# A change to a kernel

A Trainium2 kernel in Tile. Each change is traced through the code before it is run; then its result is given, and at the end why.

## The kernel

This version passes the check below.

~~~python
from contextlib import ExitStack
import concourse.bass as bass
import concourse.tile as tile
from concourse import mybir
from concourse.bass import ts
from concourse.masks import make_identity
from concourse._compat import with_exitstack
F32 = mybir.dt.float32
FR = mybir.dt.float32r
BF = mybir.dt.bfloat16
I32 = mybir.dt.int32
AF = mybir.ActivationFunctionType
ALU = mybir.AluOpType
AX = mybir.AxisListType
PSUM = bass.MemoryType.PSUM
TB = 384
@with_exitstack
def xattn_moe_kernel(
    ctx: ExitStack,
    tc: tile.TileContext,
    x: bass.AP,
    context: bass.AP,
    w_q: bass.AP,
    w_k: bass.AP,
    w_v: bass.AP,
    w_o: bass.AP,
    b_o: bass.AP,
    gate: bass.AP,
    W1: bass.AP,
    b1: bass.AP,
    W2: bass.AP,
    b2: bass.AP,
    out: bass.AP,
):
    nc = tc.nc
    P = 128
    B, S, D = x.shape
    C = context.shape[2]
    INNER = w_q.shape[1]
    DH = 64
    E, _, H = W1.shape
    G = 4
    NG = B // G
    T = G * S
    ND = D // P
    CB = C - P
    NI = INNER // P
    NH = H // P
    SCALE = DH ** -0.5
    EPS = 1e-5
    NTOK = B * S
    AHEAD = 4 * TB
    REG = NTOK - 2 * T + AHEAD
    NB = (2 * NTOK + E * (TB - 1)) // TB
    NBU = 2 * NTOK // TB + E // 2
    NBA = 7
    NT = TB // P
    assert NB % 2 == NBU % 2 and AHEAD >= 2 * T + TB
    RW = D + E + 1
    TOK = D + E
    keep = ctx.enter_context(tc.tile_pool(name="keep", bufs=1))
    slots = nc.dram_tensor("slots", (E * REG + TB, RW), F32, kind="Internal").ap()
    ident = keep.tile([P, P], F32, name="ident")
    make_identity(nc, ident)
    b1T = keep.tile([P, NH, E], F32, name="b1T")
    free = keep.tile([P, E], F32, name="free")
    for e in range(E):
        nc.gpsimd.memset(free[:, e : e + 1], float(e * REG))
    empty = keep.tile([P, NT, RW], F32, name="empty")
    nc.gpsimd.memset(empty, 0.0)
    def empties():
        emptyi = keep.tile([P, NT], I32, name="emptyi")
        nc.gpsimd.iota(emptyi, pattern=[[1, NT]], base=NTOK, channel_multiplier=NT)
        nc.vector.tensor_copy(empty[:, :, TOK], emptyi)
        nc.sync.dma_start(out=slots[E * REG :].rearrange("(p i) d -> p i d", i=NT), in_=empty)
        nc.sync.dma_start(out=out[NTOK:].rearrange("(p i) d -> p i d", i=NT), in_=empty[:, :, 0:D])
    small = ctx.enter_context(tc.tile_pool(name="small", bufs=2))
    rows = ctx.enter_context(tc.tile_pool(name="rows", bufs=1))
    order = keep.tile([P, G, E], F32, name="order")
    for e in range(E):
        nc.gpsimd.memset(order[:, :, e : e + 1], float(E - e))
    ones = keep.tile([P, P], BF, name="ones")
    nc.vector.memset(ones, 1.0)
    tri = keep.tile([P, P], BF, name="tri")
    nc.gpsimd.affine_select(
        out=tri, in_=ones, pattern=[[1, P]], compare_op=ALU.is_gt, fill=0.0, base=0, channel_multiplier=-1
    )
    toki = rows.tile([P, NG * G], I32, tag="nT", name="toki")
    nc.gpsimd.iota(toki, pattern=[[P, NG * G]], base=0, channel_multiplier=1)
    tok = keep.tile([P, NG * G], F32, name="tok")
    nc.vector.tensor_copy(tok, toki)
    half = keep.tile([P, G], F32, name="half")
    nc.gpsimd.memset(half, -0.5)
    QP = P // 4
    wg = keep.tile([P, ND, QP], F32, name="wg")
    nc.gpsimd.memset(wg, 0.0)
    def layernorm(xs, dst, name):
        mv = small.tile([P, G, 2], F32, tag="mv", name=f"mv_{name}")
        for t in range(G):
            st = small.tile([P, 6], F32, tag="st", name=f"st_{name}_{t}")
            nc.vector.bn_stats(st, xs[:, t, :])
            nc.vector.bn_aggr(mv[:, t, :], st)
        rs = small.tile([P, G], F32, tag="rs", name=f"rs_{name}")
        nc.vector.tensor_scalar(rs, mv[:, :, 1], EPS, None, ALU.add)
        nc.gpsimd.tensor_tensor(rs, rs, half, ALU.pow)
        for t in range(G):
            last = nc.vector.tensor_scalar(
                dst[:, t, 0:D], xs[:, t, :], mv[:, t, 0:1], rs[:, t : t + 1], ALU.subtract, ALU.mult
            )
        return last
    def flat(p):
        return p.rearrange("p t s -> p (t s)")
    scaled = []
    def best(g, n, score):
        m = small.tile([P, G], F32, tag="m", name=f"m{n}_{g}")
        nc.vector.tensor_reduce(m, score, AX.X, ALU.max)
        key = small.tile([P, G, E], F32, tag="key", name=f"key{n}_{g}")
        nc.vector.tensor_tensor(key, score, m.unsqueeze(2).to_broadcast([P, G, E]), ALU.is_equal)
        nc.vector.tensor_tensor(key, key, order, ALU.mult)
        km = small.tile([P, G], F32, tag="km", name=f"km{n}_{g}")
        nc.vector.tensor_reduce(km, key, AX.X, ALU.max)
        hot = small.tile([P, G, E], F32, tag=f"hot{n}", name=f"hot{n}_{g}")
        nc.vector.tensor_tensor(hot, key, km.unsqueeze(2).to_broadcast([P, G, E]), ALU.is_equal)
        return hot
    def dispatch(g, xs):
        row = rows.tile([P, G, RW], F32, tag="row", name=f"row_{g}")
        with tc.issue_after(layernorm(xs, row, f"f{g}").ins):
            nc.vector.tensor_copy(row[:, :, TOK], tok[:, ts(g, G)])
        nc.scalar.dma_start(
            out=out[g * T : (g + 1) * T].rearrange("(t p) d -> p t d", p=P), in_=xs
        )
        yield
        nT = rows.tile([P, ND, T], F32, tag="nT", name=f"nT_{g}")
        for c in range(ND):
            pt = ps_tr.tile([P, G, P], F32, tag="tr", name=f"np_{g}_{c}")
            for t in range(G):
                nc.tensor.transpose(pt[:, t, :], row[:, t, ts(c, P)], ident)
            (nc.scalar.copy if c == 0 else nc.vector.tensor_copy)(nT[:, c], flat(pt))
        yield
        pl = ps_mm.tile([P, T // 2], F32, tag="mm", name=f"pl_{g}")
        for h in range(2):
            for c in range(ND):
                nc.tensor.matmul(
                    pl[ts(2 * h + c, QP)], wg[:, c], nT[:, c, ts(h, T // 2)], start=True, stop=True
                )
        lg = nT[:, 0, 0 : T // 2]
        nc.scalar.copy(lg, pl)
        yield
        pg = ps_mm.tile([P, 2, P], F32, tag="mm", name=f"pg_{g}")
        for k in range(2):
            nc.tensor.transpose(pg[:, k], lg[:, ts(k, P)], ident)
        yield
        raw = small.tile([P, G, E], F32, tag="praw", name=f"praw_{g}")
        pgv = pg.rearrange("p k (h c e) -> p h k e c", h=2, c=ND)
        for h in range(2):
            nc.vector.tensor_reduce(raw[:, ts(h, 2)], pgv[:, h, :, 0:E], AX.X, ALU.add)
        m = small.tile([P, G], F32, tag="gm", name=f"gm_{g}")
        nc.vector.tensor_reduce(m, raw, AX.X, ALU.max)
        nc.vector.tensor_tensor(raw, raw, m.unsqueeze(2).to_broadcast([P, G, E]), ALU.subtract)
        nc.scalar.activation(raw, raw, AF.Exp)
        s = small.tile([P, G], F32, tag="gs", name=f"gs_{g}")
        nc.vector.tensor_reduce(s, raw, AX.X, ALU.add)
        nc.vector.reciprocal(s, s)
        nc.vector.tensor_tensor(raw, raw, s.unsqueeze(2).to_broadcast([P, G, E]), ALU.mult)
        hot1 = best(g, 1, raw)
        rest = small.tile([P, G, E], F32, tag="rest", name=f"rest_{g}")
        nc.vector.scalar_tensor_tensor(rest, hot1, -2.0, raw, ALU.mult, ALU.add)
        hot2 = best(g, 2, rest)
        both = small.tile([P, G + 1, E], BF, tag="both", name=f"both_{g}")
        nc.gpsimd.memset(both[:, G], 0.0)
        nc.vector.tensor_tensor(both[:, 0:G], hot1, hot2, ALU.add)
        for _ in range(2 if g == NG - 1 else 1):
            yield
        pr = ps_mm.tile([P, G + 1, E], F32, tag="mm", name=f"pr_{g}")
        nc.tensor.matmul(pr, tri, both, start=True, stop=False)
        for t in range(1, G + 1):
            last = t == G
            nc.tensor.matmul(pr[:, t:, :], ones, both[:, : G + 1 - t, :], start=False, stop=last)
        slot = small.tile([P, G, E], F32, tag="slot", name=f"slot_{g}")
        nc.vector.tensor_tensor(
            slot, pr[:, 0:G, :], free.unsqueeze(1).to_broadcast([P, G, E]), ALU.add
        )
        nc.vector.tensor_tensor(free, pr[:, G, :], free, ALU.add)
        nc.vector.tensor_tensor(raw, raw, both[:, 0:G], ALU.mult)
        nc.vector.tensor_reduce(s, raw, AX.X, ALU.add)
        nc.vector.tensor_scalar(s, s, 1e-12, None, ALU.max)
        nc.vector.reciprocal(s, s)
        nc.vector.tensor_tensor(
            row[:, :, D : D + E], raw, s.unsqueeze(2).to_broadcast([P, G, E]), ALU.mult
        )
        yield
        sel = small.tile([P, 2, G], F32, tag="sel", name=f"sel_{g}")
        for n, hot in ((0, hot1), (1, hot2)):
            nc.vector.tensor_tensor(hot, hot, slot, ALU.mult)
            nc.vector.tensor_reduce(sel[:, n, :], hot, AX.X, ALU.add)
        idx = small.tile([P, 2, G], I32, tag="idx", name=f"idx_{g}")
        nc.vector.tensor_copy(idx, sel)
        for k in range(2 * G):
            if k in (2, 5) or g == NG - 1:
                yield
            t, n = divmod(k, 2)
            with tc.issue_after(scaled[-1]):
                d = nc.gpsimd.indirect_dma_start(
                    out=slots,
                    out_offset=bass.IndirectOffsetOnAxis(ap=idx[:, n, t : t + 1], axis=0),
                    in_=row[:, t, :],
                    in_offset=None,
                )
            tc.add_to_no_dep_group("dispatch", d.ins)
            tc.declare_no_dep(d.ins, group="dispatch", reason="each token and choice has its own slot")
            if g >= NG - 2:
                tc.add_to_no_dep_group("last", d.ins)
    ps_mm = ctx.enter_context(tc.tile_pool(name="ps_mm", bufs=4, space=PSUM))
    ps_tr = ctx.enter_context(tc.tile_pool(name="ps_tr", bufs=2, space=PSUM))
    NK = -(-NTOK // TB)
    def numbered(meta, pattern, base, name):
        i = meta.tile([P] + [n for _, n in pattern], I32, tag="numbers", name=f"{name}i")
        nc.gpsimd.iota(i, pattern=pattern, base=base, channel_multiplier=0)
        f = meta.tile([P] + [n for _, n in pattern], F32, name=name)
        nc.vector.tensor_copy(f, i)
        return f
    def schedule(meta, n, count, begin, name):
        cum = meta.tile([P, E + 1], F32, name=f"cum{name}")
        nc.vector.memset(cum[:, 0:1], 0.0)
        nc.vector.tensor_copy(cum[:, 1:], count)
        for e in range(1, E):
            nc.vector.tensor_tensor(cum[:, e + 1 : e + 2], cum[:, e + 1 : e + 2], cum[:, e : e + 1], ALU.add)
        blk = numbered(meta, [[1, n], [0, E + 1]], 0, f"blk{name}")
        ge = meta.tile([P, n, E + 1], F32, name=f"ge{name}")
        nc.vector.tensor_tensor(ge, blk, cum.unsqueeze(1).to_broadcast([P, n, E + 1]), ALU.is_ge)
        hot = meta.tile([P, n, E], F32, name=f"hot{name}")
        nc.vector.tensor_tensor(hot, ge[:, :, 0:E], ge[:, :, 1:], ALU.subtract)
        shift = meta.tile([P, E], F32, name=f"shift{name}")
        nc.vector.scalar_tensor_tensor(shift, cum[:, 0:E], -float(TB), begin, ALU.mult, ALU.add)
        first = meta.tile([P, n, E], F32, name=f"first{name}")
        nc.vector.scalar_tensor_tensor(
            first, blk[:, :, 0:E], float(TB), shift.unsqueeze(1).to_broadcast([P, n, E]), ALU.mult, ALU.add
        )
        nc.vector.tensor_tensor(first, first, hot, ALU.mult)
        nos = meta.tile([P, 2, n], F32, name=f"nos{name}")
        nc.vector.tensor_reduce(nos[:, 0, :], first, AX.X, ALU.add)
        nc.vector.scalar_tensor_tensor(
            nos[:, 0, :], ge[:, :, E], float(E * REG), nos[:, 0, :], ALU.mult, ALU.add
        )
        nc.vector.tensor_reduce(nos[:, 1, :], ge[:, :, 1:E], AX.X, ALU.add)
        nosi = meta.tile([P, 2, n], I32, name=f"nosi{name}")
        nc.vector.tensor_copy(nosi, nos)
        return hot, nosi
    def multiples(meta, base, op, name):
        lim = numbered(meta, [[REG, E], [TB, NK]], base, f"lim{name}")
        nc.vector.tensor_tensor(lim, lim, free.unsqueeze(2).to_broadcast([P, E, NK]), op)
        count = meta.tile([P, E], F32, name=f"count{name}")
        nc.vector.tensor_reduce(count, lim, AX.X, ALU.add)
        return count
    plan = {}
    def prefill():
        freei = keep.tile([P, E], I32, name="freei")
        nc.vector.tensor_copy(freei, free)
        for e in range(E):
            r = nc.sync.value_load(freei[0:1, e : e + 1], min_val=e * REG, max_val=e * REG + NTOK - 2 * T)
            d = nc.sync.dma_start(
                out=slots[bass.ds(r, AHEAD), :].rearrange("(n p i) d -> p n (i d)", i=NT, p=P),
                in_=empty.rearrange("p i d -> p (i d)").unsqueeze(1).to_broadcast([P, AHEAD // TB, NT * RW]),
            )
            tc.add_to_no_dep_group("fill", d.ins)
            tc.declare_no_dep(d.ins, group="fill", reason="each expert has its own region")
    def rest(meta):
        done = meta.tile([P, E], F32, name="done")
        nc.vector.tensor_reduce(done, plan["A"][0].rearrange("p n e -> p e n"), AX.X, ALU.add)
        count = multiples(meta, 0, ALU.is_lt, "B")
        total = meta.tile([P, 1], F32, name="total")
        nc.vector.tensor_reduce(total, count, AX.X, ALU.add)
        plan["used"] = meta.tile([P, 1], I32, name="used")
        nc.vector.tensor_copy(plan["used"], total)
        nc.vector.tensor_tensor(count, count, done, ALU.subtract)
        begin = meta.tile([P, E], F32, name="begin")
        nc.vector.scalar_tensor_tensor(begin, done, float(TB), plan["start"], ALU.mult, ALU.add)
        plan["B"] = schedule(meta, NB - NBA, count, begin, "B")
    def of(b, what):
        hot, nosi = plan["A" if b < NBA else "B"]
        return (hot if what == "hot" else nosi), (b if b < NBA else b - NBA)
    behind = []
    def numbers(b):
        nosi, k = of(b, "nosi")
        r = nc.sync.value_load(nosi[0:1, 0, k : k + 1], min_val=0, max_val=E * REG)
        e = nc.sync.value_load(nosi[0:1, 1, k : k + 1], min_val=0, max_val=E - 1)
        return r, e
    def fetch(b):
        with tc.issue_after(behind[-1]) if behind else ExitStack():
            r, e = numbers(b)
        w1 = wpool.tile([P, ND, H], F32, tag="w1", name=f"w1_{b}")
        nc.sync.dma_start(
            out=w1,
            in_=W1[bass.ds(e, 1)].rearrange("o (c p) h -> p (o c) h", p=P),
        )
        xb = bpool.tile([P, NT, RW], F32, tag="xb", name=f"xb_{b}")
        d = nc.sync.dma_start(out=xb, in_=slots[bass.ds(r, TB), :].rearrange("(p i) d -> p i d", i=NT))
        if b < NBA:
            tc.declare_no_dep(d.ins, group="last", reason="full blocks end before the last groups' slots")
        behind.append(d.ins)
        return xb, w1, e
    def fetch_second(b, e):
        w2 = wpool.tile([P, NH, D], F32, tag="w2", name=f"w2_{b}")
        nc.sync.dma_start(
            out=w2,
            in_=W2[bass.ds(e, 1)].rearrange("o (c p) d -> p (o c) d", p=P),
        )
        bb = wpool.tile([P, D], F32, tag="bb", name=f"bb_{b}", bufs=3)
        nc.sync.dma_start(out=bb, in_=b2[bass.ds(e, 1)].rearrange("o d -> (o d)").partition_broadcast(P))
        return w2, bb
    def split(hi, lo, src):
        nc.scalar.copy(hi, src)
        nc.vector.tensor_tensor(lo, src, hi.bitcast(F32), ALU.subtract)
    def prepare_first(b, xb, w1):
        x_hi = bpool.tile([P, ND, TB], FR, tag="x_hi", name=f"bx_hi_{b}")
        x_lo = bpool.tile([P, ND, TB], FR, tag="x_lo", name=f"bx_lo_{b}")
        w_hi = wpool.tile([P, ND, H], FR, tag="w1_hi", name=f"w1_hi_{b}")
        w_lo = wpool.tile([P, ND, H], FR, tag="w1_lo", name=f"w1_lo_{b}")
        bias = bpool.tile([P, NH], F32, tag="bias", name=f"bias_{b}")
        gt = bpool.tile([P, NT], F32, tag="gt", bufs=4, name=f"gt_{b}")
        tk = bpool.tile([P, NT], I32, tag="tk", bufs=4, name=f"tk_{b}")
        def parts():
            for c in range(ND):
                pt = ps_tr.tile([P, TB], F32, tag="tr", name=f"bxp_{b}_{c}")
                for t in range(NT):
                    nc.tensor.transpose(pt[:, ts(t, P)], xb[:, t, ts(c, P)], ident)
                split(x_hi[:, c], x_lo[:, c], pt)
                split(w_hi[:, c], w_lo[:, c], w1[:, c])
                if c == 0:
                    hot, k = of(b, "hot")
                    bs = bpool.tile([P, NH, E], F32, tag="bs", name=f"bs_{b}")
                    nc.vector.tensor_tensor(
                        bs, b1T, hot[:, k].unsqueeze(1).to_broadcast([P, NH, E]), ALU.mult
                    )
                    nc.vector.tensor_reduce(bias, bs, AX.X, ALU.add)
                if c == 1:
                    hot, k = of(b, "hot")
                    gs = bpool.tile([P, NT, E], F32, tag="gs", name=f"gs_{b}")
                    nc.vector.tensor_tensor(
                        gs, xb[:, :, D : D + E], hot[:, k].unsqueeze(1).to_broadcast([P, NT, E]), ALU.mult
                    )
                    nc.vector.tensor_reduce(gt, gs, AX.X, ALU.add)
                    nc.vector.tensor_copy(tk, xb[:, :, TOK])
                yield
        return (x_hi, x_lo, w_hi, w_lo, bias), (gt, tk), parts()
    def prepare_second(b, w2):
        w_hi = wpool.tile([P, NH, D], FR, tag="w2_hi", name=f"w2_hi_{b}")
        w_lo = wpool.tile([P, NH, D], FR, tag="w2_lo", name=f"w2_lo_{b}")
        def parts():
            for c in range(ND):
                half = ts(c, NH // ND)
                split(w_hi[:, half], w_lo[:, half], w2[:, half])
                yield
        return (w_hi, w_lo), parts()
    def first_layer(b, n, x_hi, x_lo, w_hi, w_lo, bias):
        ph = ps_mm.tile([P, TB], F32, tag="mm", name=f"ph_{b}_{n}")
        for c in range(ND):
            terms = [(w_hi, x_hi), (w_hi, x_lo), (w_lo, x_hi)]
            for k, (w, a) in enumerate(terms):
                nc.tensor.matmul(
                    ph, w[:, c, ts(n, P)], a[:, c], start=(c + k == 0), stop=(c == ND - 1 and k == 2)
                )
        h = hp.tile([P, TB], F32, tag="h", name=f"h_{b}_{n}")
        nc.scalar.activation(h, ph, AF.Relu, bias=bias[:, n : n + 1])
        h_hi = hp.tile([P, TB], FR, tag=f"h_hi{n}", name=f"h_hi_{b}_{n}")
        nc.scalar.activation(h_hi, ph, AF.Relu, bias=bias[:, n : n + 1])
        h_lo = hp.tile([P, TB], FR, tag=f"h_lo{n}", name=f"h_lo_{b}_{n}")
        nc.vector.tensor_tensor(h_lo, h, h_hi.bitcast(F32), ALU.subtract)
        return h_hi, h_lo
    def second_layer(b, t, hs, bb, w_hi, w_lo, gt, tk):
        y = bpool.tile([P, D], F32, tag="y", name=f"y_{b}_{t}", bufs=3)
        pool, tag = (ps_y, "y") if t < 2 else (ps_mm, "mm")
        py = pool.tile([P, D], F32, tag=tag, name=f"py_{b}_{t}")
        for n in range(NH):
            h_hi, h_lo = hs[n]
            terms = [(h_hi, w_hi), (h_hi, w_lo), (h_lo, w_hi)]
            for k, (a, w) in enumerate(terms):
                nc.tensor.matmul(
                    py, a[:, ts(t, P)], w[:, n], start=(n + k == 0), stop=(n == NH - 1 and k == 2)
                )
        nc.vector.tensor_tensor(y, py, bb, ALU.add)
        nc.gpsimd.tensor_tensor(y, y, gt[:, t : t + 1].to_broadcast([P, D]), ALU.mult)
        d = nc.gpsimd.indirect_dma_start(
            out=out,
            out_offset=bass.IndirectOffsetOnAxis(ap=tk[:, t : t + 1], axis=0),
            in_=y,
            in_offset=None,
            compute_op=ALU.add,
        )
        tc.add_to_no_dep_group(f"combine{b}", d.ins)
        tc.declare_no_dep(d.ins, group=f"combine{b}", reason="an expert has a token once")
    def experts(begin, end):
        behind.clear()
        got = {b: fetch(b) for b in range(begin, begin + 2)}
        w2, bb = fetch_second(begin, got[begin][2])
        first, gated, parts = prepare_first(begin, *got[begin][:2])
        yield
        for _ in parts:
            yield
        pend = None
        for b in range(begin, end):
            got.pop(b)
            if b + 2 < end:
                got[b + 2] = fetch(b + 2)
            second, parts2 = prepare_second(b, w2)
            if b + 1 < end:
                following, gated2, parts = prepare_first(b + 1, *got[b + 1][:2])
            hs = []
            for n in range(NH):
                hs.append(first_layer(b, n, *first))
                next(parts if n < ND else parts2, None)
                if pend is not None and n > 0:
                    second_layer(pend[0], n - 1, *pend[1:])
                yield
            pend = (b, hs, bb) + second + gated
            if b + 1 < end:
                w2, bb = fetch_second(b + 1, got[b + 1][2])
            first, gated = following, gated2
        for t in range(NT):
            second_layer(pend[0], t, *pend[1:])
    with ExitStack() as ctx1:
        const = ctx1.enter_context(tc.tile_pool(name="const", bufs=1))
        xpool = ctx1.enter_context(tc.tile_pool(name="xpool", bufs=2))
        one = ctx1.enter_context(tc.tile_pool(name="one", bufs=1))
        two = ctx1.enter_context(tc.tile_pool(name="two", bufs=2))
        early = ctx1.enter_context(ExitStack())
        inputs = early.enter_context(tc.tile_pool(name="inputs", bufs=1, side="right"))
        inputs2 = early.enter_context(tc.tile_pool(name="inputs2", bufs=2, side="right"))
        ps_sc = early.enter_context(tc.tile_pool(name="ps_sc", bufs=1, space=PSUM))
        def load_x(g):
            xs = xpool.tile([P, G, D], F32, tag="x", name=f"x_{g}")
            nc.sync.dma_start(out=xs, in_=x[g * G : (g + 1) * G].rearrange("b p d -> p b d"))
            return xs
        def load_context(g):
            cs = inputs.tile([P, G, 2 * P], F32, tag="ctx", name=f"ctx_{g}")
            src = context[g * G : (g + 1) * G].rearrange("b p d -> p b d")
            nc.sync.dma_start(out=cs[:, :, 0:C], in_=src)
            nc.sync.dma_start(out=cs[:, :, C : C + CB], in_=src[:, :, P:C])
            return cs
        def halves(dst_hi, dst_lo, src, scale=1.0):
            nc.scalar.mul(dst_hi, src, scale)
            nc.vector.scalar_tensor_tensor(dst_lo, src, scale, dst_hi.bitcast(F32), ALU.mult, ALU.subtract)
        def weights(n, parts, scale=1.0):
            hi = inputs.tile([P, 2, INNER], FR, name=f"w{n}_hi")
            lo = inputs.tile([P, 2, INNER], FR, name=f"w{n}_lo")
            def columns():
                for k in range(2):
                    cols = ts(k, INNER // 2)
                    raw = two.tile([P, 2, INNER // 2], F32, tag="at", bufs=3, name=f"w{n}_{k}")
                    for r, c, src in parts:
                        nc.sync.dma_start(out=raw[r, c], in_=src[:, cols])
                    yield
                    halves(hi[:, :, cols], lo[:, :, cols], raw, scale)
                    yield
            return (hi, lo), columns()
        def query_weights():
            return weights("q", [(slice(0, P), c, w_q[ts(c, P)]) for c in range(ND)], SCALE)
        def context_weights(n, w):
            lower, upper = slice(0, CB), slice(CB, P)
            return weights(n, [(slice(0, P), 0, w[0:P]), (lower, 1, w[P:C]), (upper, 1, w[P:C])])
        def output_weights():
            hi = const.tile([P, NI, D], FR, name="wo_hi")
            lo = const.tile([P, NI, D], FR, name="wo_lo")
            wov = w_o.rearrange("(c p) n -> p c n", p=P)
            for c in range(2):
                raw = two.tile([P, NI // 2, D], F32, tag="at", bufs=3, name=f"wo_{c}")
                nc.sync.dma_start(out=raw, in_=wov[:, ts(c, NI // 2)])
                halves(hi[:, ts(c, NI // 2)], lo[:, ts(c, NI // 2)], raw)
            return hi, lo
        def first_bias():
            b1r = const.tile([E * NH, P], F32, name="b1r")
            nc.sync.dma_start(out=b1r, in_=b1.rearrange("e (c p) -> (e c) p", p=P))
            b1p = ps_mm.tile([P, E, NH], F32, tag="mm", name="b1p")
            nc.tensor.transpose(b1p.rearrange("p e n -> p (e n)"), b1r, ident[: E * NH, : E * NH])
            nc.vector.tensor_copy(b1T, b1p.rearrange("p e n -> p n e"))
        keys = []
        for n in range(2):
            pair = []
            for s_ in ("hi", "lo"):
                k = inputs.tile([P, G, 2, S], FR, name=f"k_{s_}{n}")
                nc.gpsimd.memset(k.bitcast(F32), 0.0)
                pair.append(k)
            keys.append(pair)
        turned = []
        def context_side(g):
            cs = cin.pop(g)
            pt = ps_tr.tile([P, G, P], F32, tag="tr", name=f"cap_{g}")
            for t in range(G):
                nc.tensor.transpose(pt[:, t, :], cs[:, t, 0:P], ident)
            a_hi = inputs2.tile([P, T], FR, tag="ca_hi", name=f"ca_hi_{g}")
            nc.scalar.copy(a_hi, flat(pt))
            a_lo = inputs2.tile([P, T], FR, tag="ca_lo", name=f"ca_lo_{g}")
            nc.vector.tensor_tensor(a_lo, flat(pt), a_hi.bitcast(F32), ALU.subtract)
            pt = ps_tr.tile([P, G, P], F32, tag="tr", name=f"cbp_{g}")
            for t in range(G):
                nc.tensor.transpose(pt[:, t, :], cs[:, t, P : 2 * P], ident)
            b = inputs2.tile([P, T], FR, tag="cb", name=f"cb_{g}")
            turned.append(nc.scalar.copy(b, flat(pt)).ins)
            nc.vector.tensor_tensor(b[CB:P], flat(pt)[CB:P], b.bitcast(F32)[CB:P], ALU.subtract)
            return a_hi, a_lo, b
        def normalised(g):
            xn = inputs.tile([P, G, D], F32, tag="xn", name=f"xn_{g}")
            layernorm(xin[g], xn, f"a{g}")
            return xn
        def add_bias(g):
            with tc.issue_after(scaled[-1]):
                nc.gpsimd.tensor_tensor(xin[g], xin[g], bo.unsqueeze(1).to_broadcast([P, G, D]), ALU.add)
        def query_side(g, xn):
            hi = inputs.tile([P, ND, T], FR, tag="x_hi", name=f"x_hi_{g}")
            lo = inputs.tile([P, ND, T], FR, tag="x_lo", name=f"x_lo_{g}")
            def parts():
                for c in range(ND):
                    pt = ps_tr.tile([P, G, P], F32, tag="tr", name=f"xp_{g}_{c}")
                    for t in range(G):
                        nc.tensor.transpose(pt[:, t, :], xn[:, t, ts(c, P)], ident)
                    turned.append(nc.scalar.copy(hi[:, c], flat(pt)).ins)
                    nc.vector.tensor_tensor(lo[:, c], flat(pt), hi[:, c].bitcast(F32), ALU.subtract)
                    yield
            return (hi, lo), parts()
        def context_terms(c, w, cols_c, cols_w):
            a_hi, a_lo, b = c
            hi, lo = w
            return [
                (a_hi[:, cols_c], hi[:, 0, cols_w]),
                (a_lo[:, cols_c], hi[:, 0, cols_w]),
                (a_hi[:, cols_c], lo[:, 0, cols_w]),
                (b[:, cols_c], hi[:, 1, cols_w]),
                (b[0:CB, cols_c], lo[0:CB, 1, cols_w]),
            ]
        def values(g, n, t, c):
            u = n * G + t
            v = one.tile([P, 512], F32, tag=f"v{n}{t}", name=f"v_{g}_{n}_{t}")
            pv = ps_mm.tile([P, 512], F32, tag="mm", name=f"pv_{g}_{u}")
            terms = context_terms(c, wv, ts(t, P), ts(n, 512))
            for k, (a, w) in enumerate(terms):
                nc.tensor.matmul(pv, a, w, start=(k == 0), stop=(k == len(terms) - 1))
            if t % 2 == 0:
                nc.vector.tensor_copy(v, pv)
            else:
                nc.scalar.copy(v, pv)
            vs[n, t] = v
        def project_queries(g, i, xT):
            hi, lo = xT
            pq = ps_mm.tile([P, T], F32, tag="mm", name=f"pq_{g}_{i}")
            terms = []
            for k in range(ND):
                terms += [
                    (wq_hi[:, k, ts(i, P)], hi[:, k]),
                    (wq_hi[:, k, ts(i, P)], lo[:, k]),
                    (wq_lo[:, k, ts(i, P)], hi[:, k]),
                ]
            for k, (w, a) in enumerate(terms):
                nc.tensor.matmul(pq, w, a, start=(k == 0), stop=(k == len(terms) - 1))
            q_hi = inputs2.tile([P, T], FR, tag="q_hi", name=f"q_hi_{g}_{i}")
            nc.scalar.copy(q_hi, pq)
            q_lo = inputs2.tile([P, T], FR, tag="q_lo", name=f"q_lo_{g}_{i}")
            nc.vector.tensor_tensor(q_lo, pq, q_hi.bitcast(F32), ALU.subtract)
            return q_hi, q_lo
        def project_keys(g, i, c):
            pk = ps_mm.tile([P, T], F32, tag="mm", name=f"pk_{g}_{i}")
            terms = context_terms(c, wk, slice(0, T), ts(i, P))
            for k, (a, w) in enumerate(terms):
                nc.tensor.matmul(pk, w, a, start=(k == 0), stop=(k == len(terms) - 1))
            k_hi, k_lo = keys[i % 2]
            pkt = pk.rearrange("p (t k) -> p t k", k=S)
            for h in range(2):
                r = ts(h, DH)
                nc.scalar.copy(k_hi[r, :, h, :], pkt[r])
            for h in range(2):
                r = ts(h, DH)
                nc.vector.tensor_tensor(k_lo[r, :, h, :], pkt[r], k_hi.bitcast(F32)[r, :, h, :], ALU.subtract)
            return k_hi, k_lo
        def projections(g, i):
            return project_queries(g, i, xT[g]) + project_keys(g, i, cT[g])
        def scores(g, i, q_hi, q_lo, k_hi, k_lo):
            sc = ps_sc.tile([P, G, 2, S], F32, tag="sc", name=f"sc_{g}_{i}")
            for t in range(G):
                terms = [(q_hi, k_hi), (q_hi, k_lo), (q_lo, k_hi)]
                for n, (q, k) in enumerate(terms):
                    nc.tensor.matmul(
                        sc[:, t].rearrange("p h k -> p (h k)"),
                        q[:, ts(t, P)],
                        k[:, t].rearrange("p h k -> p (h k)"),
                        start=(n == 0),
                        stop=(n == 2),
                    )
            scf = sc.rearrange("p t h k -> p (t h) k")
            mx = small.tile([P, 2 * G], F32, tag="mx", name=f"mx_{g}_{i}")
            nc.vector.tensor_reduce(mx, scf, AX.X, ALU.max, negate=True)
            return scf, mx
        def weights_of(g, i, scf, mx):
            at = two.tile([P, 2 * G, S], F32, tag="at", bufs=3, name=f"at_{g}_{i}")
            with tc.issue_after(turned[-1]):
                for k in range(2 * G):
                    nc.scalar.activation(at[:, k, :], scf[:, k, :], AF.Exp, bias=mx[:, k : k + 1])
            sm = small.tile([P, 2 * G], F32, tag="sm", name=f"sm_{g}_{i}")
            nc.vector.tensor_reduce(sm, at, AX.X, ALU.add)
            rc = small.tile([P, 2 * G], F32, tag="rc", name=f"rc_{g}_{i}")
            nc.vector.reciprocal(rc, sm)
            d = nc.gpsimd.tensor_tensor(at, at, rc.unsqueeze(2).to_broadcast([P, 2 * G, S]), ALU.mult)
            scaled.append(d.ins)
            return at
        def turn(g, i, at):
            aT = []
            for h in range(2):
                pt = ps_tr.tile([P, G, S], F32, tag="tr", name=f"atp_{g}_{i}_{h}")
                for t in range(G):
                    nc.tensor.transpose(pt[:, t, :], at[:, 2 * t + h, :], ident)
                a = two.tile([P, G, S], F32, tag="aT", name=f"aT_{g}_{i}_{h}")
                turned.append(nc.scalar.copy(a, pt).ins)
                aT.append(a)
            return aT
        def mix(g, i, aT):
            col = i * P % 512
            po = ps_mm.tile([P, T], F32, tag="mm", name=f"av_{g}_{i}")
            for t in range(G):
                for h in range(2):
                    nc.tensor.matmul(
                        po[ts(h, DH), ts(t, P)],
                        vs[i * P // 512, t][:, col + h * DH : col + (h + 1) * DH],
                        aT[h][:, t, :],
                        start=True,
                        stop=True,
                    )
            hi = one.tile([P, T], FR, tag=f"o_hi{i}", name=f"o_hi_{g}_{i}")
            nc.scalar.copy(hi, po)
            lo = one.tile([P, T], FR, tag=f"o_lo{i}", name=f"o_lo_{g}_{i}")
            nc.vector.tensor_tensor(lo, po, hi.bitcast(F32), ALU.subtract)
            return hi, lo
        outputs = {}
        def project(g, t, oT):
            po, first = outputs.pop((g, t), (None, 0))
            if po is None:
                po = ps_mm.tile([P, D], F32, tag="mm", name=f"po_{g}_{t}")
            for i in range(first, len(oT)):
                hi, lo = oT[i]
                terms = [(hi, wo_hi), (hi, wo_lo), (lo, wo_hi)]
                for k, (a, w) in enumerate(terms):
                    nc.tensor.matmul(
                        po, a[:, ts(t, P)], w[:, i], start=(i + k == 0), stop=(i == NI - 1 and k == 2)
                    )
            if len(oT) == NI:
                nc.vector.tensor_tensor(xin[g][:, t, :], po, xin[g][:, t, :], ALU.add)
            else:
                outputs[g, t] = po, len(oT)
        NJ = NG * NI
        cT, xT, vs, qk, at = {}, {}, {}, {}, {}
        wk, wk_parts = context_weights("k", w_k)
        wv, wv_parts = context_weights("v", w_v)
        (wq_hi, wq_lo), wq_parts = query_weights()
        with tc.manual_schedule():
            cin = {0: load_context(0)}
            next(wk_parts)
            next(wv_parts)
            xin = {0: load_x(0)}
            next(wq_parts)
            cT[0] = context_side(0)
            next(wk_parts)
            next(wv_parts)
            xn = normalised(0)
            ks = [project_keys(0, i, cT[0]) for i in range(2)]
            next(wq_parts)
            for t in range(G):
                values(0, 0, t, cT[0])
            xT[0], parts = query_side(0, xn)
            for _ in parts:
                pass
            for i in range(2):
                qk[i] = project_queries(0, i, xT[0]) + ks[i]
            bo = const.tile([P, D], F32, name="bo")
            nc.sync.dma_start(out=bo, in_=b_o.partition_broadcast(P))
        for parts in (wk_parts, wq_parts, wv_parts):
            for _ in parts:
                pass
        for i in range(2):
            at[i] = weights_of(0, i, *scores(0, i, *qk.pop(i)))
        add_bias(0)
        qk[2] = projections(0, 2)
        wo_hi, wo_lo = output_weights()
        first_bias()
        nc.sync.dma_start(out=wg[:, :, 0:E], in_=gate.rearrange("(c p) e -> p c e", p=P))
        empties()
        oT = []
        routing = None
        for j in range(NJ):
            g, i = divmod(j, NI)
            more = g + 1 < NG
            if j + 3 < NJ:
                g2, i2 = divmod(j + 3, NI)
                qk[j + 3] = projections(g2, i2)
            if not more and i == 6:
                project(g, 1, oT)
            aT = turn(g, i, at.pop(j))
            if not more and i >= 5:
                project(g, 0, oT)
            if j + 2 < NJ:
                sc = scores(*divmod(j + 2, NI), *qk.pop(j + 2))
            if i == 2 and routing is not None:
                next(routing)
            if i == 4 and more:
                xT[g + 1], parts = query_side(g + 1, xn)
                for _ in parts:
                    pass
            if i < G:
                values(g, 1, i, cT[g])
            elif more:
                values(g + 1, 0, i - G, cT[g + 1])
            if i in (1, 5) and routing is not None:
                next(routing)
            if i == 2 and more:
                cT[g + 1] = context_side(g + 1)
            if j + 2 < NJ:
                at[j + 2] = weights_of(*divmod(j + 2, NI), *sc)
            oT.append(mix(g, i, aT))
            if more:
                if i == 0:
                    cin[g + 1] = load_context(g + 1)
                    xin[g + 1] = load_x(g + 1)
                elif i == 3:
                    add_bias(g + 1)
            if not more and i == 0:
                prefill()
                plan["start"] = numbered(keep, [[REG, E]], 0, "start")
                plan["A"] = schedule(keep, NBA, multiples(keep, TB, ALU.is_le, "A"), plan["start"], "A")
            if i not in (1, 4) and routing is not None:
                next(routing, None)
            if i == 1 and more:
                xn = normalised(g + 1)
            if i == NI - 1:
                for t in range(G):
                    project(g, t, oT)
                routing = dispatch(g, xin.pop(g))
                oT = []
            if not more and i == 5:
                early.close()
                wpool = ctx.enter_context(tc.tile_pool(name="wpool", bufs=2, side="right"))
                bpool = ctx.enter_context(tc.tile_pool(name="bpool", bufs=2, side="right"))
                hp = ctx.enter_context(tc.tile_pool(name="hp", bufs=2, side="right"))
                ps_y = ctx.enter_context(tc.tile_pool(name="ps_y", bufs=2, space=PSUM))
                work = experts(0, NBU)
                next(work)
            if not more and i > 5:
                next(work)
                next(work)
    meta = ctx.enter_context(tc.tile_pool(name="meta", bufs=1))
    for n, _ in enumerate(work):
        next(routing, None)
        if n == 8:
            rest(meta)
    used = nc.values_load(plan["used"][0:1, 0:1], min_val=0, max_val=NB)
    for b in range(NBU, NB, 2):
        with tc.If(used > b):
            for _ in experts(b, min(b + 2, NB)):
                pass
_INS = [
    "x", "ctx_768", "L0_xattn_w_q", "L0_xattn_w_k", "L0_xattn_w_v", "L0_xattn_w_o", "L0_xattn_b_o",
    "L0_ffn_gate", "L0_ffn_W1", "L0_ffn_b1", "L0_ffn_W2", "L0_ffn_b2",
]
def kernel(**inputs):
    import numpy as _np
    import concourse.bacc as _bacc
    import concourse.tile as _tile
    from concourse import mybir as _mybir
    from concourse.bass_utils import run_bass_kernel_spmd as _run
    nc = _bacc.Bacc("TRN2", target_bir_lowering=False, num_devices=1)
    arrays, args = {}, []
    for name in _INS:
        a = _np.ascontiguousarray(inputs[name])
        arrays[f"in_{name}_dram"] = a
        args.append(nc.dram_tensor(f"in_{name}_dram", a.shape, _mybir.dt.from_np(a.dtype), kind="ExternalInput").ap())
    b, s, d = inputs["x"].shape
    args.append(nc.dram_tensor("out_dram", (b * s + TB, d), _mybir.dt.float32, kind="ExternalOutput").ap())
    with _tile.TileContext(nc) as tc:
        xattn_moe_kernel(tc, *args)
    r = _run(nc, [arrays], core_ids=[0])
    return r.results[0]["out_dram"][: b * s].reshape(b, s, d)
~~~

## The check

Each version is built for the chip and then run in the instruction-level simulator with its race detector on. The run must end, and the outputs must be finite and agree with the reference within bounds. A version can fail by a data race, a semaphore race, a deadlock, NaN or inf, wrong values, a read of memory that it has not written, or a refusal by the build. The simulator fills memory that was never written with NaN and refuses most reads of bytes that still belong to an earlier tile. Tile gives a tile its slot at its first write; tiles of one tag take their slots in the order in which the code first writes them, while other ready work may be reordered; a deadlock over slots is found when the kernel is built.

## Change 1, to the kernel above

~~~diff
--- before.py
+++ after.py
@@ -473,14 +473,6 @@
             b1p = ps_mm.tile([P, E, NH], F32, tag="mm", name="b1p")
             nc.tensor.transpose(b1p.rearrange("p e n -> p (e n)"), b1r, ident[: E * NH, : E * NH])
             nc.vector.tensor_copy(b1T, b1p.rearrange("p e n -> p n e"))
-        keys = []
-        for n in range(2):
-            pair = []
-            for s_ in ("hi", "lo"):
-                k = inputs.tile([P, G, 2, S], FR, name=f"k_{s_}{n}")
-                nc.gpsimd.memset(k.bitcast(F32), 0.0)
-                pair.append(k)
-            keys.append(pair)
         turned = []
         def context_side(g):
             cs = cin.pop(g)
@@ -551,61 +543,69 @@
                 ]
             for k, (w, a) in enumerate(terms):
                 nc.tensor.matmul(pq, w, a, start=(k == 0), stop=(k == len(terms) - 1))
-            q_hi = inputs2.tile([P, T], FR, tag="q_hi", name=f"q_hi_{g}_{i}")
-            nc.scalar.copy(q_hi, pq)
-            q_lo = inputs2.tile([P, T], FR, tag="q_lo", name=f"q_lo_{g}_{i}")
-            nc.vector.tensor_tensor(q_lo, pq, q_hi.bitcast(F32), ALU.subtract)
-            return q_hi, q_lo
+            q = inputs2.tile([P, 2, T], FR, tag="q", bufs=QB, name=f"q_{g}_{i}")
+            nc.scalar.copy(q[:, 0], pq)
+            nc.vector.tensor_tensor(q[:, 1], pq, q.bitcast(F32)[:, 0], ALU.subtract)
+            qs = []
+            for h in range(2):
+                qs.append(inputs2.tile([P, T], FR, tag=f"qs{h}", bufs=SB, name=f"qs_{g}_{i}_{h}"))
+                for u in range(2):
+                    nc.sync.dma_start(out=qs[h].bitcast(F32)[ts(u, DH)], in_=q.bitcast(F32)[ts(h, DH), u])
+            return qs
         def project_keys(g, i, c):
             pk = ps_mm.tile([P, T], F32, tag="mm", name=f"pk_{g}_{i}")
             terms = context_terms(c, wk, slice(0, T), ts(i, P))
             for k, (a, w) in enumerate(terms):
                 nc.tensor.matmul(pk, w, a, start=(k == 0), stop=(k == len(terms) - 1))
-            k_hi, k_lo = keys[i % 2]
             pkt = pk.rearrange("p (t k) -> p t k", k=S)
+            k = inputs2.tile([P, G, 2, S], FR, tag="k", bufs=QB, name=f"k_{g}_{i}")
+            nc.scalar.copy(k[:, :, 0], pkt)
+            nc.vector.tensor_tensor(k[:, :, 1], pkt, k.bitcast(F32)[:, :, 0], ALU.subtract)
+            ks = []
             for h in range(2):
-                r = ts(h, DH)
-                nc.scalar.copy(k_hi[r, :, h, :], pkt[r])
-            for h in range(2):
-                r = ts(h, DH)
-                nc.vector.tensor_tensor(k_lo[r, :, h, :], pkt[r], k_hi.bitcast(F32)[r, :, h, :], ALU.subtract)
-            return k_hi, k_lo
+                ks.append(inputs2.tile([P, G, 2, S], FR, tag=f"ks{h}", bufs=SB, name=f"ks_{g}_{i}_{h}"))
+                for u in range(2):
+                    nc.sync.dma_start(out=ks[h].bitcast(F32)[ts(u, DH)], in_=k.bitcast(F32)[ts(h, DH)])
+            return ks
         def projections(g, i):
-            return project_queries(g, i, xT[g]) + project_keys(g, i, cT[g])
-        def scores(g, i, q_hi, q_lo, k_hi, k_lo):
-            sc = ps_sc.tile([P, G, 2, S], F32, tag="sc", name=f"sc_{g}_{i}")
+            ks = project_keys(g, i, cT[g])
+            return project_queries(g, i, xT[g]), ks
+        def scores(g, i, h, qs, ks):
+            if h == 0:
+                at[g * NI + i] = two.tile([P, 2, G, S], F32, tag="at", bufs=3, name=f"at_{g}_{i}")
+                sums[g * NI + i] = small.tile([P, 2, G], F32, tag="sm", name=f"sm_{g}_{i}")
+            a = at[g * NI + i][:, h]
+            sc = ps_sc.tile([P, G, 2, S], F32, tag="sc", name=f"sc_{g}_{i}_{h}")
             for t in range(G):
-                terms = [(q_hi, k_hi), (q_hi, k_lo), (q_lo, k_hi)]
-                for n, (q, k) in enumerate(terms):
-                    nc.tensor.matmul(
-                        sc[:, t].rearrange("p h k -> p (h k)"),
-                        q[:, ts(t, P)],
-                        k[:, t].rearrange("p h k -> p (h k)"),
-                        start=(n == 0),
-                        stop=(n == 2),
-                    )
-            scf = sc.rearrange("p t h k -> p (t h) k")
-            mx = small.tile([P, 2 * G], F32, tag="mx", name=f"mx_{g}_{i}")
-            nc.vector.tensor_reduce(mx, scf, AX.X, ALU.max, negate=True)
-            return scf, mx
-        def weights_of(g, i, scf, mx):
-            at = two.tile([P, 2 * G, S], F32, tag="at", bufs=3, name=f"at_{g}_{i}")
-            with tc.issue_after(turned[-1]):
-                for k in range(2 * G):
-                    nc.scalar.activation(at[:, k, :], scf[:, k, :], AF.Exp, bias=mx[:, k : k + 1])
-            sm = small.tile([P, 2 * G], F32, tag="sm", name=f"sm_{g}_{i}")
-            nc.vector.tensor_reduce(sm, at, AX.X, ALU.add)
-            rc = small.tile([P, 2 * G], F32, tag="rc", name=f"rc_{g}_{i}")
-            nc.vector.reciprocal(rc, sm)
-            d = nc.gpsimd.tensor_tensor(at, at, rc.unsqueeze(2).to_broadcast([P, 2 * G, S]), ALU.mult)
-            scaled.append(d.ins)
-            return at
+                nc.tensor.matmul(
+                    sc[:, t].rearrange("p u k -> p (u k)"),
+                    qs[h][:, ts(t, P)],
+                    ks[h][:, t].rearrange("p u k -> p (u k)"),
+                    start=True,
+                    stop=True,
+                )
+            nc.scalar.copy(a, sc[:, :, 1])
+            nc.vector.tensor_tensor(a, sc[:, :, 0], a, ALU.add)
+            mx = small.tile([P, G], F32, tag="mx", name=f"mx_{g}_{i}_{h}")
+            nc.vector.tensor_reduce(mx, a, AX.X, ALU.max, negate=True)
+            return mx
+        def weights_of(g, i, h, mx):
+            a, sm = at[g * NI + i], sums[g * NI + i]
+            for t in range(G):
+                nc.scalar.activation(
+                    a[:, h, t], a[:, h, t], AF.Exp, bias=mx[:, t : t + 1], accum_out=sm[:, h, t : t + 1]
+                )
+            if h == 1:
+                rc = small.tile([P, 2, G], F32, tag="rc", name=f"rc_{g}_{i}")
+                nc.vector.reciprocal(rc, sm)
+                d = nc.gpsimd.tensor_tensor(a, a, rc.unsqueeze(3).to_broadcast([P, 2, G, S]), ALU.mult)
+                scaled.append(d.ins)
         def turn(g, i, at):
             aT = []
             for h in range(2):
                 pt = ps_tr.tile([P, G, S], F32, tag="tr", name=f"atp_{g}_{i}_{h}")
                 for t in range(G):
-                    nc.tensor.transpose(pt[:, t, :], at[:, 2 * t + h, :], ident)
+                    nc.tensor.transpose(pt[:, t, :], at[:, h, t], ident)
                 a = two.tile([P, G, S], F32, tag="aT", name=f"aT_{g}_{i}_{h}")
                 turned.append(nc.scalar.copy(a, pt).ins)
                 aT.append(a)
@@ -622,29 +622,30 @@
                         start=True,
                         stop=True,
                     )
-            hi = one.tile([P, T], FR, tag=f"o_hi{i}", name=f"o_hi_{g}_{i}")
+            hi = one.tile([P, T], FR, tag=f"o_hi{i % NO}", name=f"o_hi_{g}_{i}")
             nc.scalar.copy(hi, po)
-            lo = one.tile([P, T], FR, tag=f"o_lo{i}", name=f"o_lo_{g}_{i}")
+            lo = one.tile([P, T], FR, tag=f"o_lo{i % NO}", name=f"o_lo_{g}_{i}")
             nc.vector.tensor_tensor(lo, po, hi.bitcast(F32), ALU.subtract)
             return hi, lo
         outputs = {}
+        NO = NI // 2
         def project(g, t, oT):
-            po, first = outputs.pop((g, t), (None, 0))
-            if po is None:
-                po = ps_mm.tile([P, D], F32, tag="mm", name=f"po_{g}_{t}")
+            po, first = outputs.get((g, t), (None, 0))
             for i in range(first, len(oT)):
+                if i % NO == 0:
+                    po = ps_mm.tile([P, D], F32, tag="mm", name=f"po_{g}_{t}_{i}")
                 hi, lo = oT[i]
                 terms = [(hi, wo_hi), (hi, wo_lo), (lo, wo_hi)]
                 for k, (a, w) in enumerate(terms):
                     nc.tensor.matmul(
-                        po, a[:, ts(t, P)], w[:, i], start=(i + k == 0), stop=(i == NI - 1 and k == 2)
+                        po, a[:, ts(t, P)], w[:, i], start=(i % NO + k == 0), stop=(i % NO == NO - 1 and k == 2)
                     )
-            if len(oT) == NI:
-                nc.vector.tensor_tensor(xin[g][:, t, :], po, xin[g][:, t, :], ALU.add)
-            else:
-                outputs[g, t] = po, len(oT)
+                if i % NO == NO - 1:
+                    nc.vector.tensor_tensor(xin[g][:, t, :], po, xin[g][:, t, :], ALU.add)
+            outputs[g, t] = po, len(oT)
         NJ = NG * NI
-        cT, xT, vs, qk, at = {}, {}, {}, {}, {}
+        cT, xT, vs, qk, at, sums = {}, {}, {}, {}, {}, {}
+        QB, SB = 1, 2
         wk, wk_parts = context_weights("k", w_k)
         wv, wv_parts = context_weights("v", w_v)
         (wq_hi, wq_lo), wq_parts = query_weights()
@@ -666,14 +667,16 @@
             for _ in parts:
                 pass
             for i in range(2):
-                qk[i] = project_queries(0, i, xT[0]) + ks[i]
+                qk[i] = project_queries(0, i, xT[0]), ks[i]
             bo = const.tile([P, D], F32, name="bo")
             nc.sync.dma_start(out=bo, in_=b_o.partition_broadcast(P))
         for parts in (wk_parts, wq_parts, wv_parts):
             for _ in parts:
                 pass
         for i in range(2):
-            at[i] = weights_of(0, i, *scores(0, i, *qk.pop(i)))
+            qs, ks = qk.pop(i)
+            for h in range(2):
+                weights_of(0, i, h, scores(0, i, h, qs, ks))
         add_bias(0)
         qk[2] = projections(0, 2)
         wo_hi, wo_lo = output_weights()
@@ -688,13 +691,16 @@
             if j + 3 < NJ:
                 g2, i2 = divmod(j + 3, NI)
                 qk[j + 3] = projections(g2, i2)
+            if j + 2 < NJ:
+                qs, ks = qk.pop(j + 2)
+                mx = scores(*divmod(j + 2, NI), 0, qs, ks)
             if not more and i == 6:
                 project(g, 1, oT)
             aT = turn(g, i, at.pop(j))
             if not more and i >= 5:
                 project(g, 0, oT)
             if j + 2 < NJ:
-                sc = scores(*divmod(j + 2, NI), *qk.pop(j + 2))
+                weights_of(*divmod(j + 2, NI), 0, mx)
             if i == 2 and routing is not None:
                 next(routing)
             if i == 4 and more:
@@ -710,8 +716,10 @@
             if i == 2 and more:
                 cT[g + 1] = context_side(g + 1)
             if j + 2 < NJ:
-                at[j + 2] = weights_of(*divmod(j + 2, NI), *sc)
+                mx = scores(*divmod(j + 2, NI), 1, qs, ks)
             oT.append(mix(g, i, aT))
+            if j + 2 < NJ:
+                weights_of(*divmod(j + 2, NI), 1, mx)
             if more:
                 if i == 0:
                     cin[g + 1] = load_context(g + 1)
@@ -726,9 +734,10 @@
                 next(routing, None)
             if i == 1 and more:
                 xn = normalised(g + 1)
-            if i == NI - 1:
+            if i % NO == NO - 1:
                 for t in range(G):
                     project(g, t, oT)
+            if i == NI - 1:
                 routing = dispatch(g, xin.pop(g))
                 oT = []
             if not more and i == 5:
~~~

### Trace

1. Hunks in order.
- Hunk 1 drops the four `keys` tiles in `inputs` and their gpsimd memsets.
- Hunk 2, queries and keys: `q` and `k` staging tiles (`bufs=QB`) and `qs0/qs1`, `ks0/ks1` (`bufs=SB`), filled by `nc.sync.dma_start`.
- Hunk 2, `scores`: runs per head with one matmul per `t`; `at` becomes [P,2,G,S]; `sm` is filled by `accum_out`; `issue_after(turned[-1])` goes.
- Hunk 3: `o_hi/o_lo` tags become `i % NO`; `project` uses two accumulation groups; `sums`, `QB, SB = 1, 2` are added.
- Hunk 4: prologue calls follow the new signatures.
- Hunks 5 and 6: `scores` for head 0 moves before `turn`, head 1 before `mix`.
- Hunk 7: projection also runs at `i == 3`.

2. Shapes. `cs` holds 2*P columns, filled up to C+CB, so C=192 and CB=64. `S` is 128 and D=256, so ND=2. `values` is called for n=0 and 1 with 512 columns each, so INNER=1024, NI=8, NO=4, T=512.

3. Does the new product equal the old score? `qs[h]` partitions 0-63 come from `q[ts(h, DH), 0]`, the high part, and 64-127 from `q[ts(h, DH), 1]`, the low part. `ks[h]` holds the same key head on both partition halves, each with (hi, lo) in dim 2. A contraction over 128 partitions gives (q_hi+q_lo)·k_hi in `sc[:, t, 0]` and (q_hi+q_lo)·k_lo in `sc[:, t, 1]`. The copy and the add sum them. This is the old three terms plus lo·lo, so the value is right.

4. The zero fill is gone: is any operand byte unwritten? For `ks[h]`, u=0 and u=1 cover 128 partitions, and each DMA carries all [64,G,2,S], 1024 elements per partition. `qs[h]` gets 512 elements on both halves. Their source `k[:, :, 0]` is written by `nc.scalar.copy(k[:, :, 0], pkt)` and `k[:, :, 1]` by the subtraction. Every byte has a writer.

5. Are the DMAs legal? Both ends carry `bitcast(F32)`, so there is no cast, and the Trainium skill's "DMA: Bandwidth & Descriptors" page ties casts and accumulates, which these DMAs are not, to the gpsimd path. Dim 0 is the partition dim on both sides. Nothing touches PSUM. The matmul then reads these bytes as FR although an F32 view wrote them. The values were rounded on the write to `q` and `k`, so the bits are FR values. Whether the build demands an FR-typed producer is something the Trainium skill does not say; the old `nc.gpsimd.memset(k.bitcast(F32), 0.0)` also wrote matmul operands through an F32 view, which is partial evidence only. This risk stays open.

6. Slots of `q` and `k`, one each. In the prologue `k_0_0` feeds four DMAs, then `k_0_1` takes the slot after them. Those DMAs need `ks0/ks1` slots: i=0 and i=1 fill both. The queries do likewise. `qk[2]` comes after both prologue `scores`, which free the slots. At j=0 `qk[3]` is built while `qk[2]` is live: two slots. At j=1 `qk[4]` needs the slot of `qk[2]`, whose two heads were read at j=0. At the last build, j=NJ-4, the pattern is the same. There is no cycle over the `ks` slots inside the manual schedule either, since its third `ks` is never asked for.

7. `at`, `bufs=3`. Head 0 now writes `at[j+2]` before `turn` reads `at[j]`. Live tiles: `at[j]`, `at[j+1]`, `at[j+2]`, which is three. At j=0 the `wo` raw tiles come between; `at[0]` and `at[1]` hold two slots, and each raw leaves the third once `halves` has read it. `at[2]` then takes it. At j=1, `at[3]` takes the slot that `turn(0)` released. It fits exactly.

8. Softmax data. `a = at[...][:, h]` is [P,G,S] in `scores`, and the whole tile in `weights_of`, indexed `a[:, h, t]`. `mx` is the negated max of the sum, made before the in-place Exp. `accum_out=sm[:, h, t : t + 1]` covers all eight columns before `reciprocal` at h==1. The gpsimd product spans [P,2,G,S] with `rc.unsqueeze(3)`: three free dims, SBUF only, within the four-pair operand layout. `turn` reads `at[:, h, t]`, matching.

9. PSUM. `sc` is 4*2*128*4 = 4096 bytes, two banks; with 4 + 2 others it makes 8. Two `t` groups share a bank with `start=True` each. On the PSUM page a second `first_mm` clears bits, not data, and each group here is one matmul, so nothing is lost. Scalar reads `sc[:, :, 1]` and vector reads the same banks: the add also reads `a`, which the copy wrote, so the two are ordered. Head 1 waits for both readers through the single slot. The add has only one PSUM input.

10. `project`. Ordinary group: at i=3 `oT` has 4 entries; i=0 makes `po`, i=3 stops and adds to `xin`; `outputs` records 4. At i=7 the loop starts at 4, a new `po` opens with `start` since 4 % 4 + 0 == 0, and the second sum is added. Last group: at i=5, t=0 takes entry 4; at i=6, t=1 takes 4 and 5 and t=0 takes 5; at i=7, t=0 takes 6; the tail finishes all four. Two `po` tiles stay open over i=6 and 7, leaving two `ps_mm` slots for `mix`. Expert layers write `ps_mm` only after the final projections.

11. Could `o_hi0` be overwritten early? `mix(g, 4)` follows the four `project` calls at i=3, the last readers of entries 0-3, and later calls start at 4 or above. At the next group, `mix(g+1, 0)` follows the i=7 projections. The slot wait is satisfiable.

12. Does the earlier add to `xin[g]` disturb others? `normalised(g)` and `add_bias(g)` sit in group g-1 at i=1 and i=3, or before the loop for g=0. `dispatch` comes after i=7. They are all in order.

13. Last use of closed pools: at i=5 of the last group j+2 = NJ-1, whose head 1 runs before `early.close()`. At i=6 `j + 2 < NJ` is false. `scaled` is filled in the prologue before `add_bias(0)`. `NO`, `QB`, `SB` and `sums` are bound before any call.

14. Space: `inputs` loses 16 KiB; `inputs2` loses 8 KiB and gains 4+8+4+16 = 32 KiB; `one` loses 16 KiB. The net is 8 KiB less, and the later stage gains room.

15. Weighing: no lost write, slot cycle or wrong index was found. The riskiest access is the matmul on `qs[h]` and `ks[h]` filled by DMA; its bytes are closed by `out=ks[h].bitcast(F32)[ts(u, DH)]` over u=0,1. What remains is a possible build refusal over the F32-typed producer. The forecast is that the version passes.

Verdict before the run: it passes the check (chance of passing: 77 in 100).

### Result

The version passed the check.

## Why change 1 passed

A near version deadlocked:

~~~text
DeadlockException: Deadlock detected!
Tile both_2_4042 (needed by I-4043, InstMemset from kernel.py::170) is waiting for a slot of tag 'both' of pool 'small' (bufs=2); all of that tag's slots are held by both_0_1898, both_1_2970.
Tile k_0_1_210 (needed by I-211, InstTensorCopy from kernel.py::557) is waiting for a slot of tag 'k' of pool 'inputs2' (bufs=1); all of that tag's slots are held by k_0_0_201.
Tile pv_0_3_240 (needed by I-241, InstMatmult from kernel.py::528) is waiting for a slot of tag 'mm' of pool 'ps_mm' (bufs=4); all of that tag's slots are held by pk_0_1_204, pv_0_0_216, pv_0_1_224, pv_0_2_232.
[cut]
~~~

From that version to this one:

~~~diff
--- before.py
+++ after.py
@@ -547,5 +547,10 @@
             nc.scalar.copy(q[:, 0], pq)
             nc.vector.tensor_tensor(q[:, 1], pq, q.bitcast(F32)[:, 0], ALU.subtract)
-            return q
+            qs = []
+            for h in range(2):
+                qs.append(inputs2.tile([P, T], FR, tag=f"qs{h}", bufs=SB, name=f"qs_{g}_{i}_{h}"))
+                for u in range(2):
+                    nc.sync.dma_start(out=qs[h].bitcast(F32)[ts(u, DH)], in_=q.bitcast(F32)[ts(h, DH), u])
+            return qs
         def project_keys(g, i, c):
             pk = ps_mm.tile([P, T], F32, tag="mm", name=f"pk_{g}_{i}")
@@ -557,19 +562,13 @@
             nc.scalar.copy(k[:, :, 0], pkt)
             nc.vector.tensor_tensor(k[:, :, 1], pkt, k.bitcast(F32)[:, :, 0], ALU.subtract)
-            return k
-        def stacked(g, i, q, k):
-            ks, qs = [], []
+            ks = []
             for h in range(2):
                 ks.append(inputs2.tile([P, G, 2, S], FR, tag=f"ks{h}", bufs=SB, name=f"ks_{g}_{i}_{h}"))
-                qs.append(inputs2.tile([P, T], FR, tag=f"qs{h}", bufs=SB, name=f"qs_{g}_{i}_{h}"))
-            for h in range(2):
                 for u in range(2):
                     nc.sync.dma_start(out=ks[h].bitcast(F32)[ts(u, DH)], in_=k.bitcast(F32)[ts(h, DH)])
-                for u in range(2):
-                    nc.sync.dma_start(out=qs[h].bitcast(F32)[ts(u, DH)], in_=q.bitcast(F32)[ts(h, DH), u])
-            return qs, ks
+            return ks
         def projections(g, i):
-            k = project_keys(g, i, cT[g])
-            return stacked(g, i, project_queries(g, i, xT[g]), k)
+            ks = project_keys(g, i, cT[g])
+            return project_queries(g, i, xT[g]), ks
         def scores(g, i, h, qs, ks):
             if h == 0:
@@ -669,5 +668,5 @@
                 pass
             for i in range(2):
-                qk[i] = stacked(0, i, project_queries(0, i, xT[0]), ks[i])
+                qk[i] = project_queries(0, i, xT[0]), ks[i]
             bo = const.tile([P, D], F32, name="bo")
             nc.sync.dma_start(out=bo, in_=b_o.partition_broadcast(P))
~~~

The place most easily broken is the single staging slot of tag `k` (`QB, SB = 1, 2`). Inside `tc.manual_schedule()` the line `ks = [project_keys(0, i, cT[0]) for i in range(2)]` writes `k_0_0` and then `k_0_1`. The second can start only when every reader of the first is done.

In this version the readers stand in `project_keys` itself: `nc.sync.dma_start(out=ks[h].bitcast(F32)[ts(u, DH)], in_=k.bitcast(F32)[ts(h, DH)])`, four per call. They go into `ks0` and `ks1`, which have two slots each, so both prologue calls fit.

In the near version those reads stood in `stacked`, called only after `values` and `query_side`. So `k_0_0` was still owed reads that came later in the written order than the write of `k_0_1`. The message shows this: `k_0_1_210` waits for tag `k`, held by `k_0_0_201`. `pk_0_1_204` then cannot be emptied and keeps a `ps_mm` slot. `pv_0_0`, `pv_0_1` and `pv_0_2` keep the other three, likely because their copies stand behind the blocked ones, and `pv_0_3_240` finds none. The `both` line is likely a consequence.

The rule, that a slot is freed only after its tile's last reader, is not stated in the check's text; it is inferred from the message and from the lines that differ. The build found the cycle, so no program reached a chip.

The trace in hindsight. The forecast was right. Step 6 decided it: "`k_0_0` feeds four DMAs, then `k_0_1` takes the slot after them", which is the order the near version lacked. Step 15 ranks the F32-typed DMA operand as riskiest instead. The pass settles step 5's doubt for these operands in this build and simulator: `qs[h]` and `ks[h]`, filled from the SBUF tiles `q` and `k` through `bitcast(F32)` DMAs, are accepted. Recounted: `ks` slots two live at j=0; `at` three live; PSUM 4 + 2 + 2 = 8 banks; SBUF 16 + 8 + 16 - 32 = 8 KiB less. Step 2's sizes were inferred, since no input shapes are printed.

To carry over. When a staging tile with one slot is filled several times in a manually ordered stretch, check that all readers of each filling are written before the next filling, not in a helper called later.
